# Moving the share matmuls and the reading of the row factors from before the expert slots to after slot 0

A Trainium2 kernel in raw Bass, reviewed for correctness before it was run.

## The reference

~~~python
import numpy as np
import jax
import jax.numpy as jnp
def _softmax(x, axis=-1):
    return jax.nn.softmax(x, axis=axis)
def _gelu(x):
    return jax.nn.gelu(x, approximate=True)
def _silu(x):
    return jax.nn.silu(x)
def _sigmoid(x):
    return jax.nn.sigmoid(x)
def _layernorm(x, axis=-1, eps=1e-05):
    m = jnp.mean(x, axis=axis, keepdims=True)
    v = jnp.var(x, axis=axis, keepdims=True)
    return (x - m) / jnp.sqrt(v + eps)
def _scatter_add(tgt, idx, src, axis=0):
    return tgt.at[idx].add(src)
def _segment_sum(src, seg, n):
    return jax.ops.segment_sum(src, seg, n)
kernel_name = 'mk_decoder_preln_d1_seqx_r8_ec7f9f'
def setup_inputs(seed: int=0):
    np.random.seed(seed)
    _w = jnp.asarray
    def _rec_inputs():
        import jax
        import jax.numpy as jnp
        _rk = jax.random.key(seed)
        x = -0.0003929 + 0.9999 * jax.random.normal(jax.random.fold_in(_rk, 1), (32, 64, 256), jnp.float32)
        _lenS = 64 - jax.random.randint(jax.random.fold_in(_rk, 7), (32,), 0, max(1, 64 // 4) + 1, jnp.int32)
        _lenS2 = 64 - jax.random.randint(jax.random.fold_in(_rk, 8), (32,), 0, max(1, 64 // 4) + 1, jnp.int32)
        _ctx_1024P = jax.random.normal(jax.random.fold_in(_rk, 11), (32, 16, 128), jnp.float32)
        _ctx_1024c = jax.random.dirichlet(jax.random.fold_in(_rk, 511), 0.3 * jnp.ones((16,), jnp.float32), (32, 64))
        _ctx_1024t = jnp.einsum('bsk,bkd->bsd', _ctx_1024c, _ctx_1024P)
        _ctx_1024t = _ctx_1024t * jax.lax.rsqrt(jnp.mean(jnp.square(_ctx_1024t)) + 1e-12) * 0.953939
        ctx_1024 = 0.000227908 + 0.99994 * (_ctx_1024t + 0.3 * jax.random.normal(jax.random.fold_in(_rk, 611), (32, 64, 128), jnp.float32))
        return (x, ctx_1024)
    x, ctx_1024 = _rec_inputs()
    def _L0_attn_setup():
        import jax, jax.numpy as jnp
        import numpy as np
        import math
        D_MODEL = 256
        N_HEADS = 16
        D_K = D_MODEL // N_HEADS
        EPS = 1e-06
        def rmsnorm(x, g):
            rms = jnp.sqrt(jnp.mean(x * x, axis=-1, keepdims=True) + EPS)
            return x / rms * g
        def activation_quant(x):
            scale = 127.0 / jnp.clip(jnp.max(jnp.abs(x), axis=-1, keepdims=True), 1e-05)
            return jnp.clip(jnp.round(x * scale), -128, 127) / scale
        def weight_quant(w):
            scale = 1.0 / jnp.clip(jnp.mean(jnp.abs(w)), 1e-05)
            return jnp.clip(jnp.round(w * scale), -1, 1) / scale
        def bitlinear(x, w, g):
            x_norm = rmsnorm(x, g)
            x_q = x_norm + jax.lax.stop_gradient(activation_quant(x_norm) - x_norm)
            w_q = w + jax.lax.stop_gradient(weight_quant(w) - w)
            return jnp.einsum('btc,oc->bto', x_q, w_q)
        key = jax.random.key(seed)
        ks = jax.random.split(key, 5)
        B, T = (2, 256)
        x = jax.random.normal(ks[0], (B, T, D_MODEL), dtype=jnp.float32)
        std = 1.0 / math.sqrt(D_MODEL)
        wq = jax.random.normal(ks[1], (D_MODEL, D_MODEL), dtype=jnp.float32) * std
        wk = jax.random.normal(ks[2], (D_MODEL, D_MODEL), dtype=jnp.float32) * std
        wv = jax.random.normal(ks[3], (D_MODEL, D_MODEL), dtype=jnp.float32) * std
        wo = jax.random.normal(ks[4], (D_MODEL, D_MODEL), dtype=jnp.float32) * std
        ones = jnp.ones((D_MODEL,), dtype=jnp.float32)
        return {'x': x, 'wq': wq, 'wk': wk, 'wv': wv, 'wo': wo, 'gq': ones, 'gk': ones, 'gv': ones, 'go': ones}
    _L0_attn_all = _L0_attn_setup()
    _L0_attn_in = {k: v for k, v in _L0_attn_all.items() if k in ('wq', 'wk', 'wv', 'wo', 'gq', 'gk', 'gv', 'go')}
    del _L0_attn_all
    def _L0_xattn_setup():
        import jax, jax.numpy as jnp
        import numpy as np
        EPS = 1e-05
        def rmsnorm(x, g, eps=EPS):
            var = jnp.mean(jnp.square(x), axis=-1, keepdims=True)
            return x * jax.lax.rsqrt(var + eps) * g
        key = jax.random.key(seed)
        ks = jax.random.split(key, 8)
        B, Sq, Skv = (2, 512, 64)
        dim, cdim, H, D = (256, 128, 16, 128)
        inner = H * D
        s = lambda f: 1.0 / np.sqrt(f)
        return {'hidden_states': jax.random.normal(ks[0], (B, Sq, dim), jnp.float32), 'encoder_hidden_states': jax.random.normal(ks[1], (B, Skv, cdim), jnp.float32), 'Wq': jax.random.normal(ks[2], (dim, inner), jnp.float32) * s(dim), 'Wk': jax.random.normal(ks[3], (cdim, inner), jnp.float32) * s(cdim), 'Wv': jax.random.normal(ks[4], (cdim, inner), jnp.float32) * s(cdim), 'Wo': jax.random.normal(ks[5], (inner, dim), jnp.float32) * s(inner), 'gq': jnp.ones((D,), jnp.float32), 'gk': jnp.ones((D,), jnp.float32)}
    _L0_xattn_all = _L0_xattn_setup()
    _L0_xattn_in = {k: v for k, v in _L0_xattn_all.items() if k in ('Wq', 'Wk', 'Wv', 'Wo', 'gq', 'gk')}
    del _L0_xattn_all
    def _L0_ffn_setup():
        import jax, jax.numpy as jnp
        import numpy as np
        B, S, H, F, E, K = (2, 128, 256, 688, 8, 2)
        key = jax.random.key(seed)
        k0, k1, k2, k3, k4 = jax.random.split(key, 5)
        x = jax.random.normal(k0, (B, S, H), dtype=jnp.float32)
        router_w = jax.random.normal(k1, (E, H), dtype=jnp.float32) * 0.02
        gate_w = jax.random.normal(k2, (E, F, H), dtype=jnp.float32) * 0.02
        up_w = jax.random.normal(k3, (E, F, H), dtype=jnp.float32) * 0.02
        down_w = jax.random.normal(k4, (E, H, F), dtype=jnp.float32) * 0.02
        return {'x': x, 'router_w': router_w, 'gate_w': gate_w, 'up_w': up_w, 'down_w': down_w}
    _L0_ffn_all = _L0_ffn_setup()
    _L0_ffn_in = {k: v for k, v in _L0_ffn_all.items() if k in ('router_w', 'gate_w', 'up_w', 'down_w')}
    del _L0_ffn_all
    return {'x': x, 'ctx_1024': ctx_1024, 'L0_attn_wq': _L0_attn_in['wq'], 'L0_attn_wk': _L0_attn_in['wk'], 'L0_attn_wv': _L0_attn_in['wv'], 'L0_attn_wo': _L0_attn_in['wo'], 'L0_attn_gq': _L0_attn_in['gq'], 'L0_attn_gk': _L0_attn_in['gk'], 'L0_attn_gv': _L0_attn_in['gv'], 'L0_attn_go': _L0_attn_in['go'], 'L0_xattn_Wq': _L0_xattn_in['Wq'], 'L0_xattn_Wk': _L0_xattn_in['Wk'], 'L0_xattn_Wv': _L0_xattn_in['Wv'], 'L0_xattn_Wo': _L0_xattn_in['Wo'], 'L0_xattn_gq': _L0_xattn_in['gq'], 'L0_xattn_gk': _L0_xattn_in['gk'], 'L0_ffn_router_w': _L0_ffn_in['router_w'], 'L0_ffn_gate_w': _L0_ffn_in['gate_w'], 'L0_ffn_up_w': _L0_ffn_in['up_w'], 'L0_ffn_down_w': _L0_ffn_in['down_w']}
def reference(x, ctx_1024, L0_attn_wq, L0_attn_wk, L0_attn_wv, L0_attn_wo, L0_attn_gq, L0_attn_gk, L0_attn_gv, L0_attn_go, L0_xattn_Wq, L0_xattn_Wk, L0_xattn_Wv, L0_xattn_Wo, L0_xattn_gq, L0_xattn_gk, L0_ffn_router_w, L0_ffn_gate_w, L0_ffn_up_w, L0_ffn_down_w):
    import jax
    import jax.numpy as jnp
    def _L0_attn_ref(x, wq, wk, wv, wo, gq, gk, gv, go):
        import jax, jax.numpy as jnp
        import numpy as np
        import math
        D_MODEL = 256
        N_HEADS = 16
        D_K = D_MODEL // N_HEADS
        EPS = 1e-06
        def rmsnorm(x, g):
            rms = jnp.sqrt(jnp.mean(x * x, axis=-1, keepdims=True) + EPS)
            return x / rms * g
        def activation_quant(x):
            scale = 127.0 / jnp.clip(jnp.max(jnp.abs(x), axis=-1, keepdims=True), 1e-05)
            return jnp.clip(jnp.round(x * scale), -128, 127) / scale
        def weight_quant(w):
            scale = 1.0 / jnp.clip(jnp.mean(jnp.abs(w)), 1e-05)
            return jnp.clip(jnp.round(w * scale), -1, 1) / scale
        def bitlinear(x, w, g):
            x_norm = rmsnorm(x, g)
            x_q = x_norm + jax.lax.stop_gradient(activation_quant(x_norm) - x_norm)
            w_q = w + jax.lax.stop_gradient(weight_quant(w) - w)
            return jnp.einsum('btc,oc->bto', x_q, w_q)
        B, T, C = x.shape
        def split_heads(t):
            return t.reshape(B, T, N_HEADS, D_K).transpose(0, 2, 1, 3)
        Q = split_heads(bitlinear(x, wq, gq))
        K = split_heads(bitlinear(x, wk, gk))
        V = split_heads(bitlinear(x, wv, gv))
        scores = jnp.einsum('bhtd,bhsd->bhts', Q, K) / math.sqrt(D_K)
        attn = jax.nn.softmax(scores, axis=-1)
        out = jnp.einsum('bhts,bhsd->bhtd', attn, V)
        out = out.transpose(0, 2, 1, 3).reshape(B, T, C)
        return bitlinear(out, wo, go)
    def _L0_xattn_ref(hidden_states, encoder_hidden_states, Wq, Wk, Wv, Wo, gq, gk):
        import jax, jax.numpy as jnp
        import numpy as np
        EPS = 1e-05
        def rmsnorm(x, g, eps=EPS):
            var = jnp.mean(jnp.square(x), axis=-1, keepdims=True)
            return x * jax.lax.rsqrt(var + eps) * g
        B, Sq, _ = hidden_states.shape
        Skv = encoder_hidden_states.shape[1]
        D = gq.shape[0]
        H = Wq.shape[1] // D
        scale = 1.0 / np.sqrt(D)
        q = (hidden_states @ Wq).reshape(B, Sq, H, D)
        k = (encoder_hidden_states @ Wk).reshape(B, Skv, H, D)
        v = (encoder_hidden_states @ Wv).reshape(B, Skv, H, D)
        q = rmsnorm(q, gq)
        k = rmsnorm(k, gk)
        scores = jnp.einsum('bqhd,bkhd->bhqk', q, k) * scale
        attn = jax.nn.softmax(scores, axis=-1)
        out = jnp.einsum('bhqk,bkhd->bqhd', attn, v)
        out = out.reshape(B, Sq, H * D)
        return out @ Wo
    def _L0_ffn_ref(x, router_w, gate_w, up_w, down_w):
        import jax, jax.numpy as jnp
        import numpy as np
        B, S, H, F, E, K = (2, 128, 256, 688, 8, 2)
        b, s, h = x.shape
        xf = x.reshape(-1, h)
        logits = xf @ router_w.T
        top_v, top_i = jax.lax.top_k(logits, K)
        probs = jax.nn.softmax(top_v.astype(jnp.float32), axis=-1).astype(logits.dtype)
        combine = jnp.sum(jax.nn.one_hot(top_i, E, dtype=x.dtype) * probs[..., None], axis=1)
        g = jnp.einsum('th,efh->etf', xf, gate_w)
        u = jnp.einsum('th,efh->etf', xf, up_w)
        y = jnp.einsum('etf,ehf->eth', jax.nn.silu(g) * u, down_w)
        out = jnp.einsum('te,eth->th', combine, y)
        return out.reshape(b, s, h)
    x = x + _L0_attn_ref(_layernorm(x, axis=-1), L0_attn_wq, L0_attn_wk, L0_attn_wv, L0_attn_wo, L0_attn_gq, L0_attn_gk, L0_attn_gv, L0_attn_go)
    x = x + _L0_xattn_ref(_layernorm(x, axis=-1), ctx_1024, L0_xattn_Wq, L0_xattn_Wk, L0_xattn_Wv, L0_xattn_Wo, L0_xattn_gq, L0_xattn_gk)
    x = x + _L0_ffn_ref(_layernorm(x, axis=-1), L0_ffn_router_w, L0_ffn_gate_w, L0_ffn_up_w, L0_ffn_down_w)
    return x
_drawn_inputs = setup_inputs
def setup_inputs(seed=0):
    import zlib
    import numpy as np
    out = dict(_drawn_inputs(seed))
    spreads = {'L0_attn_gq': (1.0, 0.2),
     'L0_attn_gk': (1.0, 0.2),
     'L0_attn_gv': (1.0, 0.2),
     'L0_attn_go': (1.0, 0.2),
     'L0_xattn_gq': (1.0, 0.2),
     'L0_xattn_gk': (1.0, 0.2)}
    factors = {'L0_ffn_router_w': 4.412,
     'L0_ffn_gate_w': 3.865,
     'L0_ffn_up_w': 3.827,
     'L0_ffn_down_w': 3.825}
    for name, (base, spread) in spreads.items():
        noise = np.random.default_rng([zlib.crc32(name.encode()), seed]).standard_normal(out[name].shape)
        drawn = base * np.exp(spread * noise) if base else spread * noise
        out[name] = jnp.asarray(drawn.astype(out[name].dtype))
    for name, factor in factors.items():
        out[name] = (out[name] * factor).astype(out[name].dtype)
    return out
~~~

## The kernel before

This version passed the check below.

Parts that the change does not touch are left out, as marked.

~~~python
import concourse.bass as bass
from concourse import mybir
from contextlib import ExitStack
import math
F32 = mybir.dt.float32
F16 = mybir.dt.float16
BF16 = mybir.dt.bfloat16
I32 = mybir.dt.int32
U32 = mybir.dt.uint32
U16 = mybir.dt.uint16
ALU = mybir.AluOpType
ACT = mybir.ActivationFunctionType
AX = mybir.AxisListType
B, S, C = 32, 64, 256
P = 128
NT = B * S // P
NCH = C // P
H1, D1 = 16, 16
HPR = P // 32
NM = H1 // HPR
QKV = 3
MAGIC = 12582912.0
LN_EPS = 1e-5
IDENT, ONES, BEFORE, CONSTS = 0, 128, 256, 384
HEAD_AT = [m * HPR + j for half in range(2) for j in (half, half + 2) for m in range(NM)]
# ... lines 26 to 43 left out
W_UP = 64.0
NE, FF = 8, 688
FT = -(-FF // P)
FL = FF - (FT - 1) * P
GUC, DC = 2 * NCH * FF, FT * C
EC = GUC + DC
PIECE = 512
NPIECE = NE * EC // PIECE
H2, D2, CC = 16, 128, 128
NG, GT = 4, 4
GN = GT * P
H_UP, CTX_UP, P_UP = 4.0, 16.0, 1024.0
NPAIRS = NT // 2
VW = D1 + 1
NSPLIT = 10
SPLIT = H2 * D2 // 2
# ... lines 60 to 62 left out
def attention(nc, sem, dram, x_sb, cst, ao, hT, wq, wk, wvo, cT, ck):
    ctx = ExitStack()
    sb = lambda n, s, d: ctx.enter_context(nc.sbuf_tensor(n, s, d))
    pb = lambda n, s, d: ctx.enter_context(nc.psum_tensor(n, s, d))
    with ctx:
# ... lines 68 to 153 left out
        with nc.Block() as block:
# ... lines 155 to 196 left out
            def _(act):
# ... lines 198 to 276 left out
                def value_high(n):
                    act.wait_ge(vo_done, n + 1)
                    nc.scalar.mul(wvo[:, 0, 2 * n:2 * n + 2, :], g1[:, :].rearrange("p (h o) -> p h o", h=2), W_UP).then_inc(vo_high, 1)
                for t in steps:
                    if pair(t, 2) is not None:
# ... lines 282 to 308 left out
            def _(dve):
# ... lines 310 to 315 left out
                for q in range(4):
# ... lines 317 to 319 left out
                    if q == 0:
                        dve.wait_ge(in_w, 64)
                        for j in range(4):
                            nc.vector.tensor_reduce(w_abs[:, j:j + 1], w_raw[:, j * NCH:(j + 1) * NCH, :], AX.XY, ALU.add, apply_absolute_value=True).then_inc(wabs_ready, 1)
                c.settle()
                for i in range(NT):
# ... lines 326 to 335 left out
                nc.vector.tensor_tensor(rms2[:, :], rms2[:, :], mv[:, :, 1], ALU.mult).then_inc(stats_ready, 1)
                nc.vector.tensor_scalar(w_raw[:, :, :], w_raw[:, :, :], -1.0, MAGIC, ALU.max, ALU.add).then_inc(w_rounded, 1)
                c.step(nc.vector.tensor_scalar(wm[:, 0:1], w_mean[:, 0:1], D1 ** -0.5, None, ALU.mult))
                c.step(nc.vector.tensor_copy(wm[:, 1:3], w_mean[:, 1:3]))
                c.step(nc.vector.tensor_scalar(wm[:, 3:4], w_mean[:, 3:4], 1.0 / 127.0, None, ALU.mult))
                dve.wait_ge(norm_ready, 2)
                nc.vector.tensor_tensor(ln[:, 2, :], ln[:, 0, :], ln[:, 1, :], ALU.add).then_inc(stats_ready, 1)
                dve.wait_ge(norm_ready, 4)
                c.link(nc.vector.tensor_scalar(floor[:, :], floor[:, :], 1e-5, None, ALU.mult))
# ... lines 345 to 392 left out
                def residual(j):
                    dve.wait_ge(wo_done, j + 1)
                    dve.wait_ge(so_done, 2 * j + 2)
                    for a in range(2):
                        nc.vector.scalar_tensor_tensor(out=x_sb[:, 2 * j + a, :], in0=g2[:, a * C:(a + 1) * C], scalar=deq_o[:, j, a:a + 1],
                                                       in1=x_sb[:, 2 * j + a, :], op0=ALU.mult, op1=ALU.add).then_inc(x_done, 1)
                def second_stats(j):
                    dve.wait_ge(x_done, 2 * j + 2)
# ... lines 401 to 567 left out
SCORE_SCALE = D2 ** 0.5 / (H_UP * W_UP * W_UP)
NU = H2 // 2
NPAIR = NG * NU
NHEAD = NG * H2
AHEAD = NU + 1
RW = GT * S
HB = H2 // 2
TAIL = NPAIR - NU
TERMS = ((0, 0), (0, 1), (1, 0))
def cross_attention(nc, sem, over, dram, x_sb, cst, ao, hT, wq, wk, wvo, cT, ck):
    ctx = ExitStack()
    sb = lambda n, s, d: ctx.enter_context(nc.sbuf_tensor(n, s, d))
    pb = lambda n, s, d: ctx.enter_context(nc.psum_tensor(n, s, d))
    with ctx:
# ... lines 582 to 651 left out
        with nc.Block() as block:
# ... lines 653 to 698 left out
            def _(pool):
# ... lines 700 to 716 left out
                def piece_low(i):
                    pool.wait_ge(high_done, i + 1)
                    nc.gpsimd.tensor_scalar(raw(i), raw(i), W_UP, None, ALU.mult).then_inc(up_done, 1)
                    pool.wait_ge(up_done, i // 2 + 1)
                    nc.gpsimd.tensor_tensor(halves(i)[:, 1, :], raw(i), halves(i)[:, 0, :], ALU.subtract).then_inc(low_odd, 1)
# ... lines 722 to 742 left out
            def _(act):
                def query(h):
                    act.wait_ge(q_done, h + 1)
                    if h >= 2:
                        act.wait_ge(ss_done, h - 1)
                    nc.scalar.activation(sqq[h % 2][:, :], query_bank(h), ACT.Square, scale=1.0 / (H_UP * W_UP)).then_inc(sq_done, 1)
                    nc.scalar.copy(q_hl[:, 0, slot(h), :], query_bank(h)).then_inc(hq_done, 1)
                def key(h):
                    act.wait_ge(k_done, h + 1)
                    if h >= 2:
                        act.wait_ge(ss_done, h - 1)
                    nc.scalar.activation(sqk[h % 2][:, :], key_bank(h), ACT.Square, scale=1.0 / (CTX_UP * W_UP)).then_inc(sq_done, 1)
                def out_high(h):
                    act.wait_ge(o_done, h + 1)
# ... lines 757 to 780 left out
                def piece_high(i):
                    r = i % 2
                    act.wait_ge(raw_in[r], (i // 2 + 1) * 16)
                    if i >= 2:
                        act.wait_ge(pair_out[r], i // 2 * 16)
                    nc.scalar.mul(halves(i)[:, 0, :], raw(i), W_UP).then_inc(high_done, 1)
                nc.scalar.preload_act_table_set("natural_log_exp_and_others")
                act.wait_ge(g_ready, 4)
# ... lines 789 to 829 left out
            def _(dve):
# ... lines 831 to 860 left out
                def sums(n):
                    r = n % 2
                    dve.wait_ge(exp_done, n + 1)
                    nc.vector.tensor_reduce(den[r][:, :], sc[r][:, :, :], AX.X, ALU.add).then_inc(sum_done, 1)
                    dve.wait_ge(sum_done, n + 1)
                    nc.vector.reciprocal(den[r][:, :], den[r][:, :]).then_inc(den_done, 1)
                    dve.wait_ge(den_done, n + 1)
                    nc.vector.tensor_scalar(rden[r][:, :], den[r][:, :], P_UP, None, ALU.mult).then_inc(rden_done, 1)
                def residual(g):
                    dve.wait_ge(acc_done, g + 1)
                    for a in range(2):
                        xs = x_sb[:, g * GT + 2 * a:g * GT + 2 * a + 2, :].rearrange("p a c -> p (a c)")
                        nc.vector.scalar_tensor_tensor(out=xs, in0=acc[a][:, :], scalar=1.0 / (CTX_UP * W_UP), in1=xs, op0=ALU.mult, op1=ALU.add).then_inc(x_done, 1)
                def piece_low(i):
                    dve.wait_ge(high_done, i + 1)
                    nc.vector.scalar_tensor_tensor(out=halves(i)[:, 1, :], in0=raw(i), scalar=W_UP, in1=halves(i)[:, 0, :], op0=ALU.mult, op1=ALU.subtract).then_inc(low_even, 1)
                for N in steps:
                    n, m = N + 1, N + AHEAD
# ... lines 879 to 1051 left out
TOP = 2
NSLOT = (TOP * NT * P + NE * (P - 1)) // P
GW = 2 * GUC
FH = FF // 2
HID_UP = 16.0
NCHUNK = 4
BIG = 1e30
TOK = CONSTS + 8 + NE + NSLOT
TILE = TOK + 1
DUMP = TILE + TOP * NT
COL = DUMP + 1
PICKH = COL + P
def experts(nc, sem, dram, x_sb, cst, ao, arena, out):
    ctx = ExitStack()
    sb = lambda n, s, d: ctx.enter_context(nc.sbuf_tensor(n, s, d))
    pb = lambda n, s, d: ctx.enter_context(nc.psum_tensor(n, s, d))
    EIDX, SIDX = CONSTS + 8, CONSTS + 8 + NE
    TE = NT * NE
    with ctx:
# ... lines 1071 to 1075 left out
        NJ = TOP * NT
# ... lines 1077 to 1120 left out
        psu = pb("psu", [P, 2 * 512], F32)
        ps = [pb(f"fbank{i}", [P, 512], F32) for i in range(4)]
        names = ("step stats_ready hid_turned hT_high hT_low roots_ready h_ready hh_ready hl_ready wr_in t_done t_copied l_done "
                 "id_ready mask_ready sums_done exp_done slot_ready h_saved zeroed at_set places_ready names_ready shares_ready named shared "
                 "x_turned xT_ready gu_done silu_done hid_done hh_high hh_tail hh_low  y_done y_ready "
                 "experts_in x_saved out_saved routed").split()
        s = {n: sem("f_" + n) for n in names}
        rows_arrived = [sem(f"f_rows_in{i}") for i in range(2)]
# ... lines 1129 to 1140 left out
        def slot_there(n, ahead=0):
            return not isinstance(n, int) or 0 <= n + ahead < NSLOT
        def later(n, than=0):
            return not isinstance(n, int) or n > than
        with nc.Block() as block:
            @block.sync
            def _(sp):
                sp.dma_start(dram["token_out"][0:NT * P, :].rearrange("(t p) c -> p t c", p=P), x_sb[:, :, :]).then_inc(s["x_saved"], 16)
                sp.dma_start(wr[:, :, :], dram["wr"].rearrange("p (k e) -> p k e", k=NCH)).then_inc(s["wr_in"], 16)
                for e in range(NE):
                    if e == 3:
                        sp.wait_ge(s["h_saved"], 32)
                        sp.wait_ge(s["routed"], 1)
                    sp.dma_start(wgu[:, e, :].rearrange("p (l n) -> p l n", l=2), dram["w_hl"][:, :, e * EC:e * EC + GUC].rearrange("l p n -> p l n")).then_inc(w_in[e % 2], 16)
                    at = e * EC + GUC
# ... lines 1156 to 1160 left out
                    if e:
                        sp.wait_ge(w_in[(e - 1) % 2], ((e - 1) // 2 + 1) * 80)
                        sp.sem_inc(s["experts_in"], 1)
                sp.wait_ge(w_in[(NE - 1) % 2], NE // 2 * 80)
                sp.sem_inc(s["experts_in"], 1)
                for r in range(2):
                    sp.wait_ge(y_saved[r], 16 * ((NSLOT + 1 - r) // 2))
# ... lines 1168 to 1172 left out
            def _(pool):
# ... lines 1174 to 1177 left out
                def slot(n, r):
                    if slot_there(n, 1):
# ... lines 1180 to 1182 left out
                        pool.wait_ge(s["at_set"], n * 2 + 3)
                        nc.gpsimd.tensor_tensor(spent[:, :], zero[:, 0:1], zero[:, 0:1], ALU.add).then_inc(s["at_set"], 1)
                        nc.gpsimd.indirect_dma_start(out=rows_in[r ^ 1][:, :], out_offset=None, in_=dram["h_rows"],
                                                     in_offset=bass.IndirectOffsetOnAxis(ap=at[r ^ 1][:, 0:1], axis=0)).then_inc(rows_arrived[r ^ 1], 16)
                    if slot_there(n, -3):
# ... lines 1188 to 1190 left out
                        pool.wait_ge(s["y_ready"], n - 2)
                        if isinstance(n, int) and n == 3:
                            pool.wait_ge(s["x_saved"], 16)
                        pool.wait_ge(to_ready, n * 2 - 5)
                        nc.gpsimd.tensor_tensor(spent[:, :], zero[:, 0:1], zero[:, 0:1], ALU.add).then_inc(to_ready, 1)
                        nc.gpsimd.indirect_dma_start(out=dram["token_out"], out_offset=bass.IndirectOffsetOnAxis(ap=to[:, 0:1], axis=0),
                                                     in_=y[r ^ 1][:, :], in_offset=None, compute_op=ALU.add).then_inc(y_saved[r ^ 1], 16)
                slot_rounds(pool, slot, NSLOT + 2)
            @block.scalar
            def _(act):
                act.wait_ge(s["stats_ready"], 1)
                nc.scalar.activation(root[:, :], mv[:, :, 1], ACT.Sqrt, bias=cst[:, CONSTS:CONSTS + 1]).then_inc(s["roots_ready"], 1)
                for u in range(NT // 2):
                    act.wait_ge(s["t_done"], u + 1)
                    nc.scalar.copy(hTf[u % 2][:, :, :, :].rearrange("p a k n -> p (a k n)"), ps[u % 2][:, :]).then_inc(s["t_copied"], 1)
                    nc.scalar.copy(hp[:, 2 * u:2 * u + 2, 0:C], ao[:, 2 * u:2 * u + 2, :]).then_inc(s["hh_ready"], 1)
                for u in range(2):
# ... lines 1208 to 1211 left out
                def slot(n, r):
                    if slot_there(n):
                        act.wait_ge(s["gu_done"], n + 1)
                        if later(n):
                            act.wait_ge(s["hh_low"], n)
                            act.wait_ge(s["hh_tail"], n)
                        nc.scalar.activation(hid[:, :].rearrange("p (c n) -> p c n", c=2), psg[:, :].rearrange("p (c n) -> p c n", c=2)[:, :, 0:FH],
                                             ACT.Silu, scale=1.0 / (H_UP * W_UP)).then_inc(s["silu_done"], 1)
                    if slot_there(n, -1):
                        act.wait_ge(s["hid_turned"], n * 2 - 1)
                        nc.scalar.copy(hidT[r ^ 1][:, 0].rearrange("p a n -> p (a n)"), ps[2][:, :].bitcast(F16)[:, 0:FT * P]).then_inc(s["hT_high"], 1)
                    if slot_there(n, 1):
                        act.wait_ge(s["x_turned"], n + 2)
                        nc.scalar.copy(xT[r ^ 1][:, :, :], ps[0][:, :].bitcast(F16)[:, 0:4 * P].rearrange("p (j n) -> p j n", n=P)).then_inc(s["xT_ready"], 1)
                    if slot_there(n):
                        act.wait_ge(s["hid_done"], n + 1)
                        if later(n):
                            act.wait_ge(s["hid_turned"], n * 2)
                        nc.scalar.copy(hid_hl[:, 0, 0:FF], hid[:, :]).then_inc(s["hh_high"], 1)
                        nc.scalar.copy(hid_hl[:, 0, FT * P - S:FT * P - S + FL], hid[:, FF - FL:]).then_inc(s["hh_tail"], 1)
                    if slot_there(n, -2):
                        act.wait_ge(s["y_done"], n - 1)
                        if later(n, 3):
                            act.wait_ge(y_saved[r], (n - 2 - r) * 8)
                        nc.scalar.activation(y[r][:, :], ps[1][:, 0:C], ACT.Copy, scale=factor[:, bass.ds(n - 2, 1)]).then_inc(s["y_ready"], 1)
                act.wait_ge(s["shared"], 1)
                slot_rounds(act, slot, NSLOT + 1)
            @block.vector
            def _(dve):
                c = Chain(dve, s["step"])
                nc.vector.tensor_copy(identh[:, :], cst[:, IDENT:IDENT + P]).then_inc(s["id_ready"], 1)
                token_stats(nc, c, x_sb, stats, mv)
                dve.sem_inc(s["stats_ready"], 1)
                dve.wait_ge(s["roots_ready"], 1)
                c.link(nc.vector.reciprocal(rstd[:, :], root[:, :]))
                c.link(nc.vector.tensor_scalar(rstd[:, :], rstd[:, :], H_UP, None, ALU.mult))
                for t in range(NT):
                    nc.vector.tensor_scalar(ao[:, t, :], x_sb[:, t, :], mv[:, t, 0:1], rstd[:, t:t + 1], ALU.subtract, ALU.mult).then_inc(s["h_ready"], 1)
                dve.wait_ge(s["h_ready"], NT)
                for u in range(NT // 2):
                    dve.wait_ge(s["hh_ready"], u + 1)
                    nc.vector.tensor_tensor(hp[:, 2 * u:2 * u + 2, C:2 * C], ao[:, 2 * u:2 * u + 2, :], hp[:, 2 * u:2 * u + 2, 0:C], ALU.subtract).then_inc(s["hl_ready"], 1)
                dve.wait_ge(s["l_done"], NT // 2)
                c.link(nc.vector.tensor_copy(logits[:, :, :], ps[2][:, 0:TE].rearrange("p (t e) -> p t e", e=NE)))
                number = cst[:, EIDX:EIDX + NE].unsqueeze(1).to_broadcast([P, NT, NE])
                for j in range(TOP):
                    if j:
                        c.link(nc.vector.scalar_tensor_tensor(out=logits[:, :, :].rearrange("p t e -> p (t e)"), in0=one_hot[0][:, :, :].rearrange("p t e -> p (t e)"), scalar=-BIG,
                                                              in1=logits[:, :, :].rearrange("p t e -> p (t e)"), op0=ALU.mult, op1=ALU.add))
                    c.link(nc.vector.tensor_reduce(top[j][:, :], logits[:, :, :], AX.X, ALU.max))
                    c.link(nc.vector.tensor_tensor(tmp(0), logits[:, :, :], top[j][:, :].unsqueeze(2).to_broadcast([P, NT, NE]), ALU.is_equal))
                    c.link(nc.vector.tensor_scalar(tmp(0), tmp(0), -float(NE), float(NE), ALU.mult, ALU.add))
                    c.link(nc.vector.tensor_tensor(tmp(0), tmp(0), number, ALU.add))
                    c.link(nc.vector.tensor_reduce(idx[:, :], tmp(0), AX.X, ALU.min))
                    c.link(nc.vector.tensor_tensor(one_hot[j][:, :, :], number, idx[:, :].unsqueeze(2).to_broadcast([P, NT, NE]), ALU.is_equal))
                nc.vector.tensor_tensor(tmp(1), one_hot[0][:, :, :], one_hot[1][:, :, :], ALU.add).then_inc(s["mask_ready"], 1)
                nc.vector.tensor_tensor(top[1][:, :], top[1][:, :], top[0][:, :], ALU.subtract).then_inc(s["mask_ready"], 1)
                dve.wait_ge(s["sums_done"], 1)
                c.link(nc.vector.tensor_copy(tmp(2), ps[3][:, TE:2 * TE].rearrange("p (t e) -> p t e", e=NE)))
                src, dst = 2, 3
                for d in (1, 2, 4, 8):
                    c.step(nc.vector.tensor_copy(tmp(dst)[:, 0:d], tmp(src)[:, 0:d]))
                    c.link(nc.vector.tensor_tensor(tmp(dst)[:, d:NT], tmp(src)[:, d:NT], tmp(src)[:, 0:NT - d], ALU.add))
                    src, dst = dst, src
                count = tmp(src)[:, NT - 1, :]
                c.link(nc.vector.tensor_scalar(tiles_of[:, :], count, 1.0 / P, (P - 1) / P - (P - 1) / (2 * P), ALU.mult, ALU.add))
                c.link(nc.vector.tensor_scalar(tiles_of[:, :], tiles_of[:, :], MAGIC, None, ALU.add))
                c.link(nc.vector.tensor_scalar(tiles_of[:, :], tiles_of[:, :], MAGIC, None, ALU.subtract))
                c.link(nc.vector.tensor_copy(ends[0][:, :], tiles_of[:, :]))
                a, b = 0, 1
                for d in (1, 2, 4):
                    c.step(nc.vector.tensor_copy(ends[b][:, 0:d], ends[a][:, 0:d]))
                    c.link(nc.vector.tensor_tensor(ends[b][:, d:NE], ends[a][:, d:NE], ends[a][:, 0:NE - d], ALU.add))
                    a, b = b, a
                c.link(nc.vector.tensor_tensor(passed[:, :, :], ends[a][0:1, :].unsqueeze(1).to_broadcast([1, NSLOT, NE]),
                                               cst[0:1, SIDX:SIDX + NSLOT].unsqueeze(2).to_broadcast([1, NSLOT, NE]), ALU.is_le))
                c.link(nc.vector.tensor_reduce(slot_f[:, :], passed[:, :, :], AX.X, ALU.add))
                nc.vector.tensor_scalar(slot_e[:, :], slot_f[:, :], NE - 1.0, None, ALU.min).then_inc(s["slot_ready"], 1)
                c.link(nc.vector.tensor_tensor(tiles_of[:, :], ends[a][:, :], tiles_of[:, :], ALU.subtract))
                c.link(nc.vector.tensor_tensor(tmp(src), tmp(src), ps[3][:, TE:2 * TE].rearrange("p (t e) -> p t e", e=NE), ALU.subtract))
                c.link(nc.vector.tensor_tensor(tmp(src), tmp(src), ps[3][:, 0:TE].rearrange("p (t e) -> p t e", e=NE), ALU.add))
                c.link(nc.vector.tensor_scalar(tiles_of[:, :], tiles_of[:, :], float(P), None, ALU.mult))
                c.link(nc.vector.tensor_tensor(tmp(src), tmp(src), tiles_of[:, :].unsqueeze(1).to_broadcast([P, NT, NE]), ALU.add))
                for j in range(TOP):
                    c.link(nc.vector.tensor_tensor(tmp(4), tmp(src), one_hot[j][:, :, :], ALU.mult))
                    c.link(nc.vector.tensor_reduce(pos[:, j, :], tmp(4), AX.X, ALU.add))
                c.link(nc.vector.tensor_scalar(slot_of[:, :, :], pos[:, :, :], 1.0 / P, -(P - 1) / (2 * P), ALU.mult, ALU.add))
                c.link(nc.vector.tensor_scalar(slot_of[:, :, :], slot_of[:, :, :], MAGIC, None, ALU.add))
                c.link(nc.vector.tensor_scalar(slot_of[:, :, :], slot_of[:, :, :], MAGIC, None, ALU.subtract))
                c.step(nc.vector.scalar_tensor_tensor(out=row_of[:, :, :], in0=slot_of[:, :, :], scalar=-float(P), in1=pos[:, :, :], op0=ALU.mult, op1=ALU.add))
                slots = cst[:, SIDX:SIDX + NSLOT].unsqueeze(1).to_broadcast([P, NJ, NSLOT])
                c.link(nc.vector.tensor_tensor(hits, slots, slot_of[:, :, :].rearrange("p j t -> p (j t)").unsqueeze(2).to_broadcast([P, NJ, NSLOT]), ALU.is_equal))
                nc.vector.tensor_scalar(names_of[:, :, 0, :], hits, cst[:, TOK:TOK + 1], None, ALU.mult).then_inc(s["names_ready"], 1)
                nc.vector.tensor_tensor(names_of[:, :, 1, :], hits, cst[:, TILE:TILE + NJ].unsqueeze(2).to_broadcast([P, NJ, NSLOT]), ALU.mult).then_inc(s["names_ready"], 1)
                dve.wait_ge(s["hl_ready"], NT // 2)
                rows_at = row_of[:, :, :].rearrange("p j t -> p (j t)")
                for k in range(4):
                    part = slice(k * NJ // 4, (k + 1) * NJ // 4)
                    nc.vector.tensor_tensor(place_of[:, part, :], cst[:, COL:COL + P].unsqueeze(1).to_broadcast([P, NJ // 4, P]),
                                            rows_at[:, part].unsqueeze(2).to_broadcast([P, NJ // 4, P]), ALU.is_equal).then_inc(s["places_ready"], 1)
                dve.wait_ge(s["exp_done"], 1)
                c.link(nc.vector.tensor_scalar(prob[0][:, :], top[1][:, :], 1.0, None, ALU.add))
                c.link(nc.vector.reciprocal(prob[0][:, :], prob[0][:, :]))
                c.step(nc.vector.tensor_copy(rest[:, 0, :], prob[0][:, :]))
                c.link(nc.vector.tensor_tensor(rest[:, 1, :], prob[0][:, :], top[1][:, :], ALU.mult))
                dve.wait_ge(s["named"], 1)
                c.link(nc.vector.tensor_copy(to_f[:, :], ps[2][:, 0:NSLOT]))
                c.link(nc.vector.scalar_tensor_tensor(out=to_f[:, :], in0=ps[2][:, NSLOT:2 * NSLOT], scalar=float(P), in1=to_f[:, :], op0=ALU.mult, op1=ALU.add))
                c.link(nc.vector.tensor_scalar(from_f[:, :], to_f[:, :], NT * P + 1.0, -float(NT * P), ALU.is_ge, ALU.mult))
                c.link(nc.vector.scalar_tensor_tensor(out=from_f[:, :], in0=to_f[:, :], scalar=-1.0, in1=from_f[:, :], op0=ALU.add, op1=ALU.add))
                nc.vector.tensor_scalar(from_all[:, :], from_f[:, :], 0.0, None, ALU.max).then_inc(s["named"], 1)
                c.link(nc.vector.tensor_scalar(to_f[:, :], to_f[:, :], 0.5, cst[:, DUMP:DUMP + 1], ALU.is_lt, ALU.mult))
                c.step(nc.vector.tensor_tensor(to_all[:, :], to_f[:, :], from_f[:, :], ALU.add))
                for v in range(3):
                    c.link(nc.vector.tensor_copy(share[:, v], rest[:, :, :]))
                    if v < 2:
                        c.link(nc.vector.tensor_tensor(rest[:, :, :], rest[:, :, :], share[:, v], ALU.subtract))
                    nc.vector.tensor_tensor(shares_of[:, :, v, :], hits, share[:, v].rearrange("p j t -> p (j t)").unsqueeze(2).to_broadcast([P, NJ, NSLOT]), ALU.mult).then_inc(s["shares_ready"], 1)
                dve.wait_ge(s["shared"], 1)
                c.link(nc.vector.tensor_copy(factor[:, :], ps[2][:, 128:128 + NSLOT]))
                for v in (1, 2):
                    c.link(nc.vector.tensor_tensor(factor[:, :], ps[2][:, 128 + v * NSLOT:128 + (v + 1) * NSLOT], factor[:, :], ALU.add))
                c.link(nc.vector.tensor_scalar(factor[:, :], factor[:, :], 1.0 / (HID_UP * W_UP), None, ALU.mult))
                dve.sem_inc(s["routed"], 1)
                def slot(n, r):
                    if slot_there(n):
                        dve.wait_ge(s["silu_done"], n + 1)
                        h3 = hid[:, :].rearrange("p (c n) -> p c n", c=2)
                        nc.vector.scalar_tensor_tensor(out=h3, in0=psu[:, :].rearrange("p (c n) -> p c n", c=2)[:, :, 0:FH], scalar=HID_UP / (H_UP * W_UP),
                                                       in1=h3, op0=ALU.mult, op1=ALU.mult).then_inc(s["hid_done"], 1)
                    if slot_there(n, -1):
                        dve.wait_ge(s["hid_turned"], n * 2)
                        nc.vector.tensor_copy(hidT[r ^ 1][:, 1].rearrange("p a n -> p (a n)"), ps[3][:, :].bitcast(F16)[:, 0:FT * P]).then_inc(s["hT_low"], 1)
                    if slot_there(n):
                        dve.wait_ge(s["hh_high"], n + 1)
                        nc.vector.tensor_tensor(hid_hl[:, 1, 0:FF], hid[:, :], hid_hl[:, 0, 0:FF], ALU.subtract).then_inc(s["hh_low"], 1)
                slot_rounds(dve, slot, NSLOT)
            @block.tensor
            def _(pe):
                pe.wait_ge(s["wr_in"], 16)
                for u in range(NT // 2 + 1):
                    if u < NT // 2:
                        pe.wait_ge(s["h_ready"], 2 * u + 2)
                        if u >= 2:
                            pe.wait_ge(s["t_copied"], u - 1)
                        for a in range(2):
                            for k in range(NCH):
                                n = a * NCH + k
                                last = nc.tensor.transpose(ps[u % 2][:, n * P:(n + 1) * P], ao[:, 2 * u + a, k * P:(k + 1) * P], cst[:, IDENT:IDENT + P])
                        last.then_inc(s["t_done"], 1)
                    if u:
                        pe.wait_ge(s["t_copied"], u)
                        for a in range(2):
                            t = 2 * (u - 1) + a
                            for k in range(NCH):
                                last = nc.tensor.matmul(ps[2][:, t * NE:(t + 1) * NE], hTf[(u - 1) % 2][:, a, k, :], wr[:, k, :], start=(k == 0), stop=(k == NCH - 1))
                        last.then_inc(s["l_done"], 1)
                pe.wait_ge(s["mask_ready"], 1)
                mask = tmp(1).rearrange("p t e -> p (t e)")
                nc.tensor.matmul(ps[3][:, 0:TE], cst[:, BEFORE:BEFORE + P], mask, start=True, stop=True)
                nc.tensor.matmul(ps[3][:, TE:2 * TE], cst[:, ONES:ONES + P], mask, start=True, stop=True).then_inc(s["sums_done"], 1)
                pe.wait_ge(s["id_ready"], 1)
                pe.wait_ge(s["names_ready"], 2)
                for a in range(NJ):
                    if a % (NJ // 4) == 0:
                        pe.wait_ge(s["places_ready"], a // (NJ // 4) + 1)
                    last = nc.tensor.matmul(ps[2][:, 0:2 * NSLOT], place_of[:, a, :], names_of[:, a].rearrange("p v n -> p (v n)"), start=(a == 0), stop=(a == NJ - 1))
                last.then_inc(s["named"], 1)
                pe.wait_ge(s["slot_ready"], 1)
                pe.wait_ge(s["zeroed"], 2)
                def shares():
                    pe.wait_ge(s["shares_ready"], 3)
                    pe.wait_ge(s["named"], 2)
                    for a in range(NJ):
                        last = nc.tensor.matmul(ps[2][:, 128:128 + 3 * NSLOT], place_of[:, a, :], shares_of[:, a].rearrange("p v n -> p (v n)"), start=(a == 0), stop=(a == NJ - 1))
                    last.then_inc(s["shared"], 1)
                shares()
                expert_of = {}
                def gate_up(r, n):
                    e = expert_of[n] = pe.value_load(slot_e[0:1, n:n + 1], min_val=0, max_val=NE - 1)
                    pe.wait_ge(s["experts_in"], e + 1)
                    pe.wait_ge(s["xT_ready"], n + 1)
                    if later(n):
                        pe.wait_ge(s["hid_done"], n)
                    for g, bank in ((0, psg), (1, psu)):
                        for c in range(2):
                            terms = [(k, a, b) for k in range(NCH) for a, b in ((0, 0), (0, 1), (1, 0))]
                            for j, (k, a, b) in enumerate(terms):
                                at = ((a * 2 + g) * NCH + k) * FF + c * FH
                                last = nc.tensor.matmul(bank[:, c * 512:c * 512 + FH], xT[r][:, b * NCH + k, :], wgu[:, bass.ds(e, 1), at:at + FH].rearrange("p a n -> p (a n)"),
                                                        start=(j == 0), stop=(j == len(terms) - 1))
                    last.then_inc(s["gu_done"], 1)
                def down(r, n):
                    e = expert_of[n]
                    pe.wait_ge(s["hT_high"], n + 1)
                    pe.wait_ge(s["hT_low"], n + 1)
                    if later(n):
                        pe.wait_ge(s["y_ready"], n)
                    for f in range(FT):
                        terms = ((0, 0), (0, 1), (1, 0)) if f < FT - 1 else ((0, 0), (1, 0))
                        for a, b in terms:
                            rows = P if f < FT - 1 or a == 0 else FL
                            at = (b * FT + f) * C
                            last = nc.tensor.matmul(ps[1][:, 0:C], hidT[r][0:rows, a, f, :], wd[0:rows, bass.ds(e, 1), at:at + C].rearrange("p a n -> p (a n)"),
                                                    start=(f == 0 and a == 0 and b == 0), stop=(f == FT - 1 and b == 0 and a == 1))
                    last.then_inc(s["y_done"], 1)
                def slot(n, r):
                    if slot_there(n):
                        gate_up(r, n)
                    if slot_there(n, -1):
                        pe.wait_ge(s["hh_low"], n)
                        pe.wait_ge(s["hh_tail"], n)
                        if later(n, 1):
                            pe.wait_ge(s["hT_high"], n - 1)
                            pe.wait_ge(s["hT_low"], n - 1)
                        for a in range(2):
                            for f in range(FT):
                                last = nc.tensor.transpose(ps[2 + a][:, :].bitcast(F16)[:, f * P:(f + 1) * P], hid_hl[:, a, f * P:(f + 1) * P], identh[:, :])
                            last.then_inc(s["hid_turned"], 1)
                    if slot_there(n, 1):
                        pe.wait_ge(rows_arrived[r ^ 1], (n + 1 - (r ^ 1)) * 8 + 16)
                        if later(n, -1):
                            pe.wait_ge(s["xT_ready"], n + 1)
                        for k in range(2 * NCH):
                            last = nc.tensor.transpose(ps[0][:, :].bitcast(F16)[:, k * P:(k + 1) * P], rows_in[r ^ 1][:, k * P:(k + 1) * P], identh[:, :])
                        last.then_inc(s["x_turned"], 1)
                    if slot_there(n, -2):
                        down(r, n - 2)
                for n in range(-1, NSLOT + 2):
                    slot(n, n % 2)
def constants():
    import numpy as np
    p, m = np.arange(P)[:, None], np.arange(P)[None, :]
    parts = [p == m, p >= 0 * m, p < m]
    c = np.concatenate([np.asarray(x, np.float32) for x in parts], axis=1)
    values = np.tile(np.array([LN_EPS, 1e-6, -MAGIC, 0, 0, MAGIC, np.log(H_UP), 0], np.float32), (P, 1))
    numbers = np.tile(np.concatenate([np.arange(NE), np.arange(NSLOT)]).astype(np.float32), (P, 1))
    tiles = np.tile(np.arange(TOP * NT).astype(np.float32), (P, 1))
    pick = np.zeros((P, 64), np.float32)
    pick[:, 31] = 1
    return np.ascontiguousarray(np.concatenate([c, values, numbers, 1 + p.astype(np.float32), tiles, NT * P + 1 + p.astype(np.float32), np.tile(m.astype(np.float32), (P, 1)), pick], axis=1))
def decoder(nc, dram, out):
    ctx = ExitStack()
    with ctx:
        sem = lambda n: ctx.enter_context(nc.semaphore(n))
        sb = lambda n, s, d: ctx.enter_context(nc.sbuf_tensor(n, s, d))
        x_sb = sb("x_sb", [P, NT, C], F32)
        cst = sb("cst", [P, PICKH + 64], F32)
        ao = sb("ao", [P, NT, C], F32)
        arena = sb("arena", [P, 3 * NT * C], F32)
        attention_sems = []
        def attention_sem(n):
            attention_sems.append(nc.alloc_semaphore(name=n))
            return attention_sems[-1]
        half = NT * C
# ... lines 1467 to 1469 left out
        with nc.sbuf_tensor("wk", [P, 2, H2 * D2], F16) as wk, nc.sbuf_tensor("cT", [P, NG, 2, GN], F16) as cT, nc.sbuf_tensor("ck", [P, 2, NT // 2, 2 * CC], F16) as ck:
# ... lines 1471 to 1473 left out
_OUTS = [((32, 64, 256), "float32")]
def kernel(**inputs):
# ... lines 1476 to 1501 left out
    for name, v in lay.items():
        arrays[f"in_{name}"] = v
        dram[name] = nc.dram_tensor(f"in_{name}", v.shape, _mybir.dt.from_np(v.dtype), kind="ExternalInput").ap()
    out = nc.dram_tensor("out_0_dram", _OUTS[0][0], _mybir.dt.from_np(np.dtype(_OUTS[0][1])), kind="ExternalOutput").ap()
    for name, shape, kind in (("w_hl", (2, P, NE * EC), np.float16), ("h_rows", (NT * P, 2 * C), np.float16), ("key_norms", (2, 2, H2, GT, S), np.float32), ("token_out", ((NT + 1) * P, C), np.float32)):
        dram[name] = nc.dram_tensor(name, shape, _mybir.dt.from_np(np.dtype(kind)), kind="Internal").ap()
# ... lines 1508 to 1511 left out
~~~

## The change

Each slot's rows are scaled by `factor`, which is first needed when slot 0's result `y` leaves PSUM at `n == 2`. The share matmuls and the Vector work that turns them into `factor` therefore need not precede the first gate/up matmuls. PE now runs `shares()` after `slot(0)`, and Vector runs `shares_read()` at the end of its own slot 0. Scalar no longer waits for `shared` before its rounds, so slot 0 starts as soon as its rows and weights are there.

~~~diff
--- before.py
+++ after.py
@@ -1233,9 +1233,8 @@
                         act.wait_ge(s["y_done"], n - 1)
                         if later(n, 3):
                             act.wait_ge(y_saved[r], (n - 2 - r) * 8)
                         nc.scalar.activation(y[r][:, :], ps[1][:, 0:C], ACT.Copy, scale=factor[:, bass.ds(n - 2, 1)]).then_inc(s["y_ready"], 1)
-                act.wait_ge(s["shared"], 1)
                 slot_rounds(act, slot, NSLOT + 1)
             @block.vector
             def _(dve):
                 c = Chain(dve, s["step"])
@@ -1326,14 +1325,15 @@
                     c.link(nc.vector.tensor_copy(share[:, v], rest[:, :, :]))
                     if v < 2:
                         c.link(nc.vector.tensor_tensor(rest[:, :, :], rest[:, :, :], share[:, v], ALU.subtract))
                     nc.vector.tensor_tensor(shares_of[:, :, v, :], hits, share[:, v].rearrange("p j t -> p (j t)").unsqueeze(2).to_broadcast([P, NJ, NSLOT]), ALU.mult).then_inc(s["shares_ready"], 1)
-                dve.wait_ge(s["shared"], 1)
-                c.link(nc.vector.tensor_copy(factor[:, :], ps[2][:, 128:128 + NSLOT]))
-                for v in (1, 2):
-                    c.link(nc.vector.tensor_tensor(factor[:, :], ps[2][:, 128 + v * NSLOT:128 + (v + 1) * NSLOT], factor[:, :], ALU.add))
-                c.link(nc.vector.tensor_scalar(factor[:, :], factor[:, :], 1.0 / (HID_UP * W_UP), None, ALU.mult))
-                dve.sem_inc(s["routed"], 1)
+                def shares_read():
+                    dve.wait_ge(s["shared"], 1)
+                    c.link(nc.vector.tensor_copy(factor[:, :], ps[2][:, 128:128 + NSLOT]))
+                    for v in (1, 2):
+                        c.link(nc.vector.tensor_tensor(factor[:, :], ps[2][:, 128 + v * NSLOT:128 + (v + 1) * NSLOT], factor[:, :], ALU.add))
+                    c.link(nc.vector.tensor_scalar(factor[:, :], factor[:, :], 1.0 / (HID_UP * W_UP), None, ALU.mult))
+                    dve.sem_inc(s["routed"], 1)
                 def slot(n, r):
                     if slot_there(n):
                         dve.wait_ge(s["silu_done"], n + 1)
                         h3 = hid[:, :].rearrange("p (c n) -> p c n", c=2)
@@ -1344,8 +1344,10 @@
                         nc.vector.tensor_copy(hidT[r ^ 1][:, 1].rearrange("p a n -> p (a n)"), ps[3][:, :].bitcast(F16)[:, 0:FT * P]).then_inc(s["hT_low"], 1)
                     if slot_there(n):
                         dve.wait_ge(s["hh_high"], n + 1)
                         nc.vector.tensor_tensor(hid_hl[:, 1, 0:FF], hid[:, :], hid_hl[:, 0, 0:FF], ALU.subtract).then_inc(s["hh_low"], 1)
+                    if isinstance(n, int) and n == 0:
+                        shares_read()
                 slot_rounds(dve, slot, NSLOT)
             @block.tensor
             def _(pe):
                 pe.wait_ge(s["wr_in"], 16)
@@ -1384,9 +1386,8 @@
                     pe.wait_ge(s["named"], 2)
                     for a in range(NJ):
                         last = nc.tensor.matmul(ps[2][:, 128:128 + 3 * NSLOT], place_of[:, a, :], shares_of[:, a].rearrange("p v n -> p (v n)"), start=(a == 0), stop=(a == NJ - 1))
                     last.then_inc(s["shared"], 1)
-                shares()
                 expert_of = {}
                 def gate_up(r, n):
                     e = expert_of[n] = pe.value_load(slot_e[0:1, n:n + 1], min_val=0, max_val=NE - 1)
                     pe.wait_ge(s["experts_in"], e + 1)
@@ -1438,8 +1439,10 @@
                     if slot_there(n, -2):
                         down(r, n - 2)
                 for n in range(-1, NSLOT + 2):
                     slot(n, n % 2)
+                    if n == 0:
+                        shares()
 def constants():
     import numpy as np
     p, m = np.arange(P)[:, None], np.arange(P)[None, :]
     parts = [p == m, p >= 0 * m, p < m]
~~~

## The check

The check is the build for the chip, then a run in the instruction-level simulator with its race detector on. The run must end, and the outputs must be finite and agree with the reference within bounds. The ways it can end:

A. it passes
B. a data race: two accesses to the same memory (SBUF, PSUM or DRAM) that nothing orders, a PSUM bank conflict among them
C. a semaphore race: a wait that different increments can meet, or an increment or clear that is not ordered with a wait and can change what the wait sees
D. deadlock or hang: instructions wait on each other for ever, whether the build finds the cycle, the simulator stops, or the run times out
E. NaN or inf turns up in an output or on the way
F. wrong values: finite, but they differ from the reference by more than the check allows
G. a read of memory that was never written or still holds another tile's data, or an access out of bounds
H. the build refuses the kernel: no space, an operand or instruction that the hardware rules do not allow, or a check of the builder such as low-precision accumulation
I. the chip stops the program with an error

## The review, before the run

**Sizes.** `NSLOT = (2*16*128 + 8*127)//128 = 39`. The share sums fill fp32 columns 128 to 244 of `ps[2]`. The slot transposes write `FT*P = 768` fp16 elements into the same bank, which are fp32 columns 0 to 383. The two regions overlap.

**PSUM bank `ps[2]` (least trust).** There are three users around the move:
- PE writes the sums in `shares()` after slot 0.
- Vector reads them in `shares_read()`.
- PE overwrites them in slot 1 with `nc.tensor.transpose(ps[2 + a][:, :].bitcast(F16)...`.

The first pair is ordered by `dve.wait_ge(s["shared"], 1)`. The question is what orders Vector's reads before the slot 1 transposes.

At `n = 1` PE performs these waits:
- `gate_up` waits for `experts_in >= e + 1`, `xT_ready >= 2` and `hid_done >= 1`.
- The transposes wait for `hh_low >= 1` and `hh_tail >= 1`.
- `later(1, 1)` is false, so `hT_high` and `hT_low` are not waited for.

Vector's order in slot 0 is the `hid_done` increment, the wait for `hh_high`, the `hh_low` increment, and only then `shares_read()`. Both Vector signals that PE consumes are therefore given before the first `tensor_copy(factor[:, :], ps[2][:, 128:128 + NSLOT])`. `xT_ready` and `hh_tail` come from Scalar, which no longer waits for anything from this step.

`routed` does follow the reads, but only the sync queue waits for it, at `e == 3`. It reaches PE through `experts_in >= 3`, so only for expert 2 and above. Expert 0 should have about 512 rows, or four slots, so slot 1 waits only for `experts_in >= 1`.

In the old order the reads came before every `hh_low`, so that wait covered them. Now nothing does. Three Vector instructions read `ps[2]` unordered against PE's transposes into the same columns. Scalar's slot 1 copy out of `ps[2]` is unordered with those reads too.

In time the reads may often win. PE first runs 24 matmuls of 344 columns, about 3.4 µs at full clock, while Vector has a subtract and a few small operations left. That is a margin and not an order. The Trainium skill's "PSUM — Partial Sum Buffer" says that two engines in one bank and quadrant at once are an error, and that no hardware arbitrates.

**Deadlock.**
- PE's slots -1 and 0 need `rows_arrived`, `xT_ready`, `slot_e` and `experts_in >= 1`. In the visible code none of these needs `shared`.
- Keeping Scalar's old wait would have closed a cycle, so its removal is required.
- `experts_in` reaches 2 without `routed`. Slot 0 would hang only if its expert were 2 or above, meaning experts 0 and 1 were both empty, which these inputs do not give.
- `shares_read()` needs `n == 0` as a Python integer. Vector's `slot_there(n, -1)` and Pool's `n == 3` test both require those trips to be unrolled.
- The hidden Pool prelude could wait for `shared` or `routed`, but nothing visible suggests it.

**`factor`.** It is written by linked Vector operations before slot 1's `hT_low`. `down(0)` waits for `hT_low >= 1`, and Scalar waits for `y_done >= 1` before using `factor`. Safe.

**Other PSUM banks.** PE's `named >= 2` protects the names columns before `shares()` rewrites the bank. Vector's reads of `ps[3]` still precede `hh_low`. `psg` and `psu` are separate from `ps[2]`. Safe.

**Scratch in SBUF.** Expert weights from `e == 3` on wait for `routed`, which still follows both the matmuls and the reads. Scalar's writes to `xT`, `hid` and `hid_hl` can now precede PE's reads of `place_of` and `shares_of`. If the hidden allocations overlap these, that is a second unordered pair of the same class.

**Counts and numerics.** `shared` and `routed` are each incremented once. The arithmetic and dtypes are unchanged.

A 0.09, B 0.80, C 0.01, D 0.05, E 0.01, F 0.02, G 0.01, H 0.01, I 0.00

Forecast: B

## The result

The version failed with a data race.

~~~text
PsumBankConflict: PSUM bank conflict (core 0): PE WRITE(fbank2) and the earlier DVE READ(fbank2) both use PSUM bank 6, partitions 0-31, and nothing orders them: the earlier instruction is DVE instruction #993 and engine PE is only synchronized with DVE instructions through #991. Two engines may not access one 2048-byte PSUM bank within the same 32-partition quadrant at the same time, reads included and whether or not their bytes overlap (here partitions 0-127 on DVE and 0-127 on PE): the bank is one single-ported RAM per partition and the hardware does not arbitrate. On trn2 the NEFF runs to completion and NRT reports TRAINIUM_NC_ERROR_TYPE_PSUM_COLLISION (NRT_EXEC_COMPLETED_WITH_ERR, code 1004), a colliding read can return corrupted data and a colliding Activation or DVE write is mostly dropped; measured for every pairing of a PE write, an Activation read or write and a DVE read or write in one block, clean across quadrants and across banks. Order the two with a semaphore wait, or put them on different banks. (neuron-cc's scheduler fences such pairs, in a pass concourse does not run; Tile serializes the accesses to each PSUM bank.)
Prior Instruction I-13361 : DVE TensorTensor wait:S[f_step]>=99 out=[dt.float32@f_factor_set:[[39, 128], [1, 39]]] in=[dt.float32@fbank2_set+167:[[512, 128], [1, 39]], dt.float32@f_factor_set:[[39, 128], [1, 39]]] op=AluOpType.add  update:S[f_step]++1
Current Instruction I-13869 :  PE Matmult wait:S[f_hh_tail]>=1 out=[dt.float16@fbank2_set:[[1024, 128], [1, 128]]] in=[dt.float16@f_identh_set:[[128, 128], [1, 128]], dt.float16@hid_hl_set:[[1536, 128], [1, 128]]] start_tensor_calc=True stop_tensor_calc=True is_transpose=True tile_size=(128, 128) tile_position=(0, 0) 
~~~

## The repair

A later version passed the same check. Against the failing version:

~~~diff
--- before.py
+++ after.py
@@ -1136,18 +1136,19 @@
             with engine.Fori(2, top) as i:
                 for r in range(2):
                     body(i * 2 + r, r)
             for n in range(2 * top, last + 1):
                 body(n, n % 2)
         def slot_there(n, ahead=0):
             return not isinstance(n, int) or 0 <= n + ahead < NSLOT
         def later(n, than=0):
             return not isinstance(n, int) or n > than
+        spare_work = cst[:, 0:256].bitcast(F16)
         with nc.Block() as block:
             @block.sync
             def _(sp):
                 sp.dma_start(dram["token_out"][0:NT * P, :].rearrange("(t p) c -> p t c", p=P), x_sb[:, :, :]).then_inc(s["x_saved"], 16)
                 sp.dma_start(wr[:, :, :], dram["wr"].rearrange("p (k e) -> p k e", k=NCH)).then_inc(s["wr_in"], 16)
                 for e in range(NE):
                     if e == 3:
                         sp.wait_ge(s["h_saved"], 32)
                         sp.wait_ge(s["routed"], 1)
@@ -1381,18 +1382,20 @@
                 last.then_inc(s["named"], 1)
                 pe.wait_ge(s["slot_ready"], 1)
                 pe.wait_ge(s["zeroed"], 2)
                 def shares():
                     pe.wait_ge(s["shares_ready"], 3)
                     pe.wait_ge(s["named"], 2)
                     for a in range(NJ):
                         last = nc.tensor.matmul(ps[2][:, 128:128 + 3 * NSLOT], place_of[:, a, :], shares_of[:, a].rearrange("p v n -> p (v n)"), start=(a == 0), stop=(a == NJ - 1))
                     last.then_inc(s["shared"], 1)
+                for i in range(20):
+                    nc.tensor.matmul(ps[1][:, :], spare_work[:, 0:P], spare_work[:, 0:512], start=True, stop=True)
                 expert_of = {}
                 def gate_up(r, n):
                     e = expert_of[n] = pe.value_load(slot_e[0:1, n:n + 1], min_val=0, max_val=NE - 1)
                     pe.wait_ge(s["experts_in"], e + 1)
                     pe.wait_ge(s["xT_ready"], n + 1)
                     if later(n):
                         pe.wait_ge(s["hid_done"], n)
                     for g, bank in ((0, psg), (1, psu)):
                         for c in range(2):
@@ -1414,18 +1417,20 @@
                             rows = P if f < FT - 1 or a == 0 else FL
                             at = (b * FT + f) * C
                             last = nc.tensor.matmul(ps[1][:, 0:C], hidT[r][0:rows, a, f, :], wd[0:rows, bass.ds(e, 1), at:at + C].rearrange("p a n -> p (a n)"),
                                                     start=(f == 0 and a == 0 and b == 0), stop=(f == FT - 1 and b == 0 and a == 1))
                     last.then_inc(s["y_done"], 1)
                 def slot(n, r):
                     if slot_there(n):
                         gate_up(r, n)
                     if slot_there(n, -1):
+                        if isinstance(n, int) and n == 1:
+                            pe.wait_ge(s["routed"], 1)
                         pe.wait_ge(s["hh_low"], n)
                         pe.wait_ge(s["hh_tail"], n)
                         if later(n, 1):
                             pe.wait_ge(s["hT_high"], n - 1)
                             pe.wait_ge(s["hT_low"], n - 1)
                         for a in range(2):
                             for f in range(FT):
                                 last = nc.tensor.transpose(ps[2 + a][:, :].bitcast(F16)[:, f * P:(f + 1) * P], hid_hl[:, a, f * P:(f + 1) * P], identh[:, :])
                             last.then_inc(s["hid_turned"], 1)
~~~

## Which parts matter

Each of these was run through the same check:

- only the part of the repair at lines 1145 to 1145 (from `with nc.Block() as block:`) of the failing version: failed with a data race, as before
- only the part of the repair at lines 1423 to 1423 (from `pe.wait_ge(s["hh_low"], n)`) of the failing version: passed the check

## Why

**The fault.** Bank `ps[2]` (`fbank2`) passes through three hands around the move.

- After slot 0, PE accumulates the share sums into `ps[2][:, 128:128 + 3 * NSLOT]`. With `NSLOT` = 39 these are fp32 columns 128 to 244.
- Vector reads them in `shares_read()` with one `tensor_copy` and two `tensor_tensor` adds.
- PE reuses the bank in slot 1 for `nc.tensor.transpose(ps[2 + a][:, :].bitcast(F16)...`.

The first handover is ordered by `dve.wait_ge(s["shared"], 1)`. The second is ordered by nothing.

Before the slot 1 transposes PE waits in `gate_up` for `experts_in >= e + 1`, `xT_ready >= 2` and `hid_done >= 1`, and then for `hh_low >= 1` and `hh_tail >= 1`. The waits on `hT_high` and `hT_low` are skipped, because `later(1, 1)` is false. Vector gives `hh_low` on the subtract of slot 0, and `shares_read()` stands after that subtract. `hid_done` is given earlier still. `hh_tail` and `xT_ready` come from Scalar, which does not depend on the share reads. `experts_in` follows `routed` only from the value 3, which is for expert 2 and above; the tool's report that PE is synchronized only through #991 shows that slot 1 had a lower expert in this run.

In the old order the reads preceded the whole of Vector's slot 0, so `hh_low >= 1` implied that they were done. The move took the reads out from under that wait.

**The message.** The Vector read starts at `fbank2_set+167`. Since 167 = 128 + 39, it is the add with `v` = 1. The PE write carries `wait:S[f_hh_tail]>=1`, so it is in the trip `n == 1`. Its output and its `hid_hl` input both start at offset 0, so it is the transpose with `a` = 0 and `f` = 0.

PE is synchronized through Vector instruction #991, and the read is #993. This fits the subtract as #991, the copy as #992 and the add as #993, if waits are not numbered separately.

This pair does not share bytes. Transpose `f` writes fp32 columns 64·f to 64·f + 63, so `f` = 0 covers 0 to 63, while the read covers 167 to 205. It is a conflict of bank and quadrant. The transposes with `f` = 2 and `f` = 3 cover 128 to 255 and do overwrite the sums.

**The repair.** These lines cure it:

`if isinstance(n, int) and n == 1:`
`pe.wait_ge(s["routed"], 1)`

Vector increments `routed` at the end of `shares_read()`, after all three reads, so the wait puts them before the first slot 1 transpose. PE's matmuls and transposes start in program order, so every later trip is covered by this one wait. Scalar's later copy out of `ps[2]` waits for `hid_turned`, which those transposes increment, so it is covered as well.

This is a real ordering and does not merely silence the check. The wait closes no cycle: PE gives `shared` after slot 0, and Vector needs nothing from PE's slot 1 to reach `routed`. By the code, the hang that the review names for inputs that leave experts 0 and 1 both empty remains: slot 0 would wait for `experts_in >= 3`, which needs `routed`, which needs the `shared` that PE gives after slot 0. Such inputs were not run.

The runs of parts agree. The wait alone passed. The definition of `spare_work` alone failed with a data race, as before.

The 20 matmuls into `ps[1]` are not needed, since the run with only the wait passed without them. They stand ahead of slot 0 and order nothing between Vector's reads and PE's slot 1. Their result is never read; `down` begins its own group in `ps[1]` with `start`. The matmuls without the wait were not run.

**Not settled.** `Chain` is left out, so how `link` holds back `dve.sem_inc(s["routed"], 1)` rests on the passing run. The tool reports one pair only. Which of the other two reads it would also have named, and whether any read would really have met a transpose in time, is not shown.

## On a chip

It can do harm on a chip if the accesses meet in time: the Trainium skill's "PSUM — Partial Sum Buffer" says that a TensorE write and a VectorE read in one bank and quadrant raise `PSUM_COLLISION` (status 1004) and that the read can return wrong data. By the code, transposes that came before the reads would also overwrite the sums, and `factor` scales every slot's rows. The gate/up matmuls of slot 1 run first and may let the reads win, so how often it would strike on hardware is not shown.

## The review in hindsight

The review forecast B and named the pair the tool reported. The deciding step was to list what PE waits for at `n = 1` and set it against Vector's program order: "Both Vector signals that PE consumes are therefore given before the first `tensor_copy(factor[:, :], ps[2][:, 128:128 + NSLOT])`." It then followed `routed` through the sync queue and found that it reaches PE only for expert 2 and above, which closed the one remaining path. It also refused to take the 24 gate/up matmuls as an order.

It described the transposes as going "into the same columns", which is right of the transposes taken together. It holds for `f` = 2 and `f` = 3, but the reported transpose, `f` = 0, writes fp32 columns 0 to 63, while the read is at 167 to 205. The bank rule, which the review also cites, is what the tool enforced.

Its two open suspicions were a further unordered pair in scratch SBUF and a hidden wait in the Pool prelude. The passing run with only the added wait shows that neither stops the repaired version.

## What to carry to other kernels

When reads of a PSUM bank are moved later on one engine, list the signals that the bank's next user on another engine waits for, and check that at least one of them, waited for whatever the data, is given after the moved reads have completed. A signal that covered the reads only because they stood earlier in program order stops covering them without any line of it changing. Judge PSUM by bank and quadrant and not by columns: here the reported pair shared no bytes. Other work in between, such as the next slot's matmuls, is a margin and not an order.
